# First row of layer 1 reworked: odd blocks multiplied unsplit in fp32 into a second sum, with a finer software-pipelined normalisation of x across VectorE, ScalarE and GpSimd

A Trainium2 kernel in raw Bass, reviewed for correctness before it was run.

## The reference

~~~python
import numpy as np
import jax
import jax.numpy as jnp
def _softmax(x, axis=-1):
    return jax.nn.softmax(x, axis=axis)
def _gelu(x):
    return jax.nn.gelu(x, approximate=True)
def _silu(x):
    return jax.nn.silu(x)
def _sigmoid(x):
    return jax.nn.sigmoid(x)
def _layernorm(x, axis=-1, eps=1e-05):
    m = jnp.mean(x, axis=axis, keepdims=True)
    v = jnp.var(x, axis=axis, keepdims=True)
    return (x - m) / jnp.sqrt(v + eps)
def _scatter_add(tgt, idx, src, axis=0):
    return tgt.at[idx].add(src)
def _segment_sum(src, seg, n):
    return jax.ops.segment_sum(src, seg, n)
kernel_name = 'mk_adj_preln_d2_adj_r2_2010b6'
def setup_inputs(seed: int=0):
    np.random.seed(seed)
    _w = jnp.asarray
    def _rec_inputs():
        import jax
        import jax.numpy as jnp
        _gk = jax.random.key(seed)
        x = -0.000929 + 1 * jax.random.normal(jax.random.fold_in(_gk, 1), (8192, 64), jnp.float32)
        _a = jax.random.bernoulli(jax.random.fold_in(_gk, 2), 0.000244141, (8192, 8192))
        _a = jnp.logical_or(_a, jnp.swapaxes(_a, -1, -2))
        _a = jnp.logical_or(_a, jnp.eye(8192, dtype=bool))
        _af = _a.astype(jnp.float32)
        _af = _af * jax.random.uniform(jax.random.fold_in(_gk, 3), (8192, 8192), jnp.float32, 0.05, 1)
        adj = _af
        return (x, adj)
    x, adj = _rec_inputs()
    def _L0_gnn_setup():
        import jax, jax.numpy as jnp
        import numpy as np
        P_DROP = 0.1
        key = jax.random.key(seed)
        k1, k2, k3 = jax.random.split(key, 3)
        N, D = (8192, 64)
        x = jax.random.normal(k1, (N, D), dtype=jnp.float32)
        adj = jax.random.uniform(k2, (N, N), dtype=jnp.float32)
        u = jax.random.uniform(k3, (N, D), dtype=jnp.float32)
        return {'x': x, 'adj': adj, 'u': u}
    _L0_gnn_all = _L0_gnn_setup()
    _L0_gnn_in = {k: v for k, v in _L0_gnn_all.items() if k in ('u',)}
    del _L0_gnn_all
    def _L1_gnn_setup():
        import jax, jax.numpy as jnp
        import numpy as np
        N = 8192
        F_IN = 64
        F_OUT = 64
        key = jax.random.key(seed)
        k1, k2, k3 = jax.random.split(key, 3)
        inp = jax.random.normal(k1, (N, F_IN), dtype=jnp.float32)
        adj = jax.random.uniform(k2, (N, N), dtype=jnp.float32)
        limit = np.sqrt(6.0 / (F_IN + F_OUT)).astype(np.float32)
        W = jax.random.uniform(k3, (F_IN, F_OUT), dtype=jnp.float32, minval=-limit, maxval=limit)
        b = jnp.zeros((F_OUT,), dtype=jnp.float32)
        return {'input': inp, 'adj': adj, 'W': W, 'b': b}
    _L1_gnn_all = _L1_gnn_setup()
    _L1_gnn_in = {k: v for k, v in _L1_gnn_all.items() if k in ('W', 'b')}
    del _L1_gnn_all
    return {'x': x, 'adj': adj, 'L0_gnn_u': _L0_gnn_in['u'], 'L1_gnn_W': _L1_gnn_in['W'], 'L1_gnn_b': _L1_gnn_in['b']}
def reference(x, adj, L0_gnn_u, L1_gnn_W, L1_gnn_b):
    import jax
    import jax.numpy as jnp
    def _L0_gnn_ref(x, adj, u):
        import jax, jax.numpy as jnp
        import numpy as np
        P_DROP = 0.1
        keep = (u >= P_DROP).astype(x.dtype)
        x_drop = x * keep / (1.0 - P_DROP)
        return jnp.matmul(adj, x_drop)
    def _L1_gnn_ref(input, adj, W, b):
        import jax, jax.numpy as jnp
        import numpy as np
        N = 8192
        F_IN = 64
        F_OUT = 64
        h = input @ W
        out = adj @ h + b
        return out
    h = jnp.maximum(_layernorm(x, axis=-1), 0.0)
    x = x + _L0_gnn_ref(h, adj, L0_gnn_u)
    h = jnp.maximum(_layernorm(x, axis=-1), 0.0)
    x = x + _L1_gnn_ref(h, adj, L1_gnn_W, L1_gnn_b)
    return x
_drawn_inputs = setup_inputs
def setup_inputs(seed=0):
    import zlib
    import numpy as np
    out = dict(_drawn_inputs(seed))
    spreads = {'L1_gnn_b': (0.0, 0.1)}
    factors = {}
    for name, (base, spread) in spreads.items():
        noise = np.random.default_rng([zlib.crc32(name.encode()), seed]).standard_normal(out[name].shape)
        drawn = base * np.exp(spread * noise) if base else spread * noise
        out[name] = jnp.asarray(drawn.astype(out[name].dtype))
    for name, factor in factors.items():
        out[name] = (out[name] * factor).astype(out[name].dtype)
    return out
~~~

## The kernel before

This version passed the check below.

~~~python
import concourse.bass as bass
from concourse import mybir
from contextlib import ExitStack
P = 128
N = 8192
D = 64
BLK = 512
BLOCKS = N // BLK
TILES = BLK // P
BAND = 2
SLOTS = 10
CHUNK_TILES = 2
CHUNKS = TILES // CHUNK_TILES
SPLIT_BUFS = 3
COPY_BUFS = 3
H2_BUFS = 3
SUM_BANKS = 6
ROW_BANKS = 2
LEAD = 5
LAST_STAGES = 2
GROUPS = [(0, 1), (1, 4), (4, 8), (8, 16)]
SCRATCH_SLOTS = 4
DROP = 0.1
EPS = 1e-05
class Unit:
    def __init__(self, kind, i, k):
        self.kind = kind
        self.i, self.k = i, k
class Sum:
    def __init__(self, kind, i):
        self.kind, self.i = kind, i
def order_of_units():
    units, row_end = [], {}
    seen = set()
    behind = []
    for s in range(BLOCKS + 1):
        split, whole, last = [], [], []
        if s < BLOCKS:
            split = [Unit("one", s, k) for k in range(s + BAND + 1, BLOCKS)]
            split += [Unit("one", s, k) for k in range(s, min(s + BAND + 1, BLOCKS))]
            whole = [Unit("both", s, k) for k in range(s)]
            whole, last = whole[:-1], whole[-1:]
            if s == 0:
                split.sort(key=lambda t: t.k)
        again = []
        for i in range(s - BAND - 1):
            if s >= BLOCKS - LAST_STAGES or i % 2 == s % 2:
                ks = [k for k in range(i + BAND + 1, s) if (i, k) not in seen]
                seen.update((i, k) for k in ks)
                again.append([Unit("two", i, k) for k in ks])
        kept = [[Unit("two", i, s - 1)] for i in range(max(0, s - 1 - BAND), s)] if s else []
        half = len(again) // 2
        second = kept[:1] + again[:half] + kept[1:2] + again[half:] + kept[2:]
        second = [q for q in second if q]
        if s == BLOCKS:
            for batch in behind + second:
                units += batch
            break
        now = second[:-1] if len(second) > 3 else second
        start = LEAD / (len(split) + len(whole) + len(now))
        mixed = [((n + 0.5) / len(split), [t]) for n, t in enumerate(split)]
        mixed += [(n / len(whole), [t]) for n, t in enumerate(whole)]
        mixed += [(start + (1 - start) * (n + 0.5) / len(now), batch) for n, batch in enumerate(now)]
        for batch in behind:
            units += batch
        for _, batch in sorted(mixed, key=lambda m: m[0]):
            units += batch
        units += last
        behind = second[len(now):]
        row_end[s] = max(n for n, t in enumerate(units) if t.i == s and t.kind != "two")
    return units, row_end
def plan():
    units, row_end = order_of_units()
    where = {}
    loads, sums = [], []
    last_use = {}
    for n, u in enumerate(units):
        u.n = n
        last_use[(u.i, u.k), u.kind == "two" and u.k > u.i + BAND] = n
    for n, u in enumerate(units):
        again = u.kind == "two" and u.k > u.i + BAND
        kept = u.kind == "two" and not again
        if kept:
            u.load = where[u.i, u.k]
        else:
            keep = u.kind == "one" and u.k <= u.i + BAND
            load = {"i": u.i, "k": u.k, "last": last_use[(u.i, u.k), False] if keep else n, "index": len(loads)}
            loads.append(load)
            where[u.i, u.k] = u.load = load
    free = [-1] * (SLOTS - SCRATCH_SLOTS) + [BLOCKS] * SCRATCH_SLOTS
    holder = [None] * SLOTS
    uses = [0] * SLOTS
    for load in loads:
        slot = min(range(SLOTS), key=lambda q: free[q])
        load["slot"], load["before"] = slot, holder[slot]
        uses[slot] += 1
        load["arrived"] = 16 * uses[slot]
        load["scratch"] = slot >= SLOTS - SCRATCH_SLOTS and holder[slot] is None
        holder[slot], free[slot] = load, load["last"]
    chunks = both = 0
    for u in units:
        u.first_chunk = chunks
        if u.kind == "both":
            both += 1
        else:
            chunks += CHUNKS
        u.chunks, u.boths = chunks, both
    open_sums = {}
    for u in units:
        if u.kind == "two":
            key = ("band", u.i) if u.k <= u.i + BAND else ("batch", u.i)
        else:
            key = (u.kind, u.i)
        if key[0] == "batch" and key in open_sums and units[open_sums[key].last + 1] is not u:
            del open_sums[key]
        if key not in open_sums:
            open_sums[key] = Sum(*key)
            open_sums[key].first = u.n
            sums.append(open_sums[key])
        u.sum = open_sums[key]
        u.sum.last = u.n
    results = []
    for s in sums:
        if s.kind in ("one", "both"):
            s.at = row_end[s.i]
        else:
            s.at = s.last
    for s, at in row_end.items():
        results.append({"at": at, "row": s, "sums": [q for q in sums if q.kind in ("one", "both") and q.i == s]})
    results += [{"at": q.at, "row": None, "i": q.i, "sums": [q]} for q in sums if q.kind not in ("one", "both")]
    results.sort(key=lambda r: r["at"])
    copies = 0
    for n, r in enumerate(results):
        r["index"] = n
        for q in sorted(r["sums"], key=lambda q: q.last):
            q.copy = copies
            q.result = n
            copies += 1
    bank_free = [(-1, None)] * SUM_BANKS
    for q in sorted(sums, key=lambda q: q.first):
        bank = min(range(SUM_BANKS), key=lambda b: bank_free[b][0])
        q.bank, q.before = bank, bank_free[bank][1]
        assert bank_free[bank][0] < q.first, "more open sums than banks"
        bank_free[bank] = (q.at, q)
    return units, loads, results
def bass_gnn(nc, x, adj, u, w, b, out):
    f32, f32r = mybir.dt.float32, mybir.dt.float32r
    ALU, ACT, AX = mybir.AluOpType, mybir.ActivationFunctionType, mybir.AxisListType
    units, loads, results = plan()
    last_result_of = {}
    for r in results:
        last_result_of[r["row"] if r["row"] is not None else r["i"]] = r["index"]
    copied = {q.copy: q for r in results for q in r["sums"]}
    last_h2_use = {t.k: t for t in units if t.kind == "two"}
    with ExitStack() as ctx:
        def sb(name, shape, dt=f32):
            return ctx.enter_context(nc.sbuf_tensor(name, shape, dt))
        def sem(name):
            return ctx.enter_context(nc.semaphore(name))
        blocks = sb("blocks", [P, SLOTS, TILES * BLK])
        adj_hi = sb("adj_hi", [P, SPLIT_BUFS, CHUNK_TILES * BLK], f32r)
        adj_lo = sb("adj_lo", [P, SPLIT_BUFS, CHUNK_TILES * BLK], f32r)
        xd_split = sb("xd_split", [P, N // P, 2 * D], f32r)
        pair = sb("pair", [P, N // P, 2 * D])
        h2_split = sb("h2_split", [P, H2_BUFS, TILES, 2 * D], f32r)
        rows = sb("rows", [P, N // P, D])
        sums_sb = sb("sums_sb", [P, COPY_BUFS, BLK])
        fold = sb("fold", [P, D])
        fold_w = sb("fold_w", [P, D])
        pair_w = sb("pair_w", [P, 2 * D])
        bias = sb("bias", [P, D])
        eps = sb("eps", [P, 1])
        total = sb("total", [P, N // P])
        square = sb("square", [P, N // P])
        dev = sb("dev", [P, N // P])
        total2 = sb("total2", [P, TILES])
        square2 = sb("square2", [P, TILES])
        dev2 = sb("dev2", [P, TILES])
        centred2 = sb("centred2", [P, TILES, D])
        squares2 = sb("squares2", [P, TILES, D])
        scratch = blocks[:, SLOTS - SCRATCH_SLOTS:SLOTS, :].rearrange("p s n -> p (s n)")
        u_sb = scratch[:, 0:N // P * D].rearrange("p (t d) -> p t d", d=D)
        centred = scratch[:, N // P * D:2 * N // P * D].rearrange("p (t d) -> p t d", d=D)
        banks = ctx.enter_context(nc.psum_tensor("banks", [P, SUM_BANKS, BLK], f32))
        row_banks = ctx.enter_context(nc.psum_tensor("row_banks", [P, ROW_BANKS, BLK], f32))
        block_arrived = [sem(f"block_arrived{n}") for n in range(SLOTS)]
        x_arrived = [sem(f"x_arrived{n}") for n in range(len(GROUPS))]
        u_arrived = [sem(f"u_arrived{n}") for n in range(len(GROUPS))]
        weights_arrived = sem("weights_arrived")
        cleared = sem("cleared")
        constants = sem("constants")
        x_step = sem("x_step")
        x_centred = sem("x_centred")
        x_squared = sem("x_squared")
        x_summed = sem("x_summed")
        x_dev = sem("x_dev")
        keep_ready = sem("keep_ready")
        keep_scaled = sem("keep_scaled")
        xd_ready = sem("xd_ready")
        xd_hi_ready = sem("xd_hi_ready")
        xd_split_ready = sem("xd_split_ready")
        adj_hi_ready = sem("adj_hi_ready")
        adj_lo_ready = sem("adj_lo_ready")
        chunk_used = sem("chunk_used")
        both_used = sem("both_used")
        sum_copied = sem("sum_copied")
        result_ready = sem("result_ready")
        result_used = sem("result_used")
        h2_step = sem("h2_step")
        h2_summed = sem("h2_summed")
        h2_dev = sem("h2_dev")
        h2_ready = sem("h2_ready")
        stored = sem("stored")
        block = ctx.enter_context(nc.Block())
        def wait_sum_complete(eng, q):
            t = units[q.last]
            if t.kind == "both":
                eng.wait_ge(both_used, t.boths)
            else:
                eng.wait_ge(chunk_used, t.chunks)
        def tiles_of(k):
            return slice(k * TILES, (k + 1) * TILES)
        @block.sync
        def _(sp):
            for load in loads:
                before = load["before"]
                if before is not None:
                    t = units[before["last"]]
                    if t.kind == "both":
                        sp.wait_ge(both_used, t.boths)
                    else:
                        sp.wait_ge(adj_lo_ready, t.chunks)
                elif load["scratch"]:
                    sp.wait_ge(xd_ready, len(GROUPS))
                sp.dma_start(blocks[:, load["slot"], :], adj[load["i"] * BLOCKS + load["k"], :, :])\
                    .then_inc(block_arrived[load["slot"]], 16)
            order = sorted(range(BLOCKS), key=lambda i: last_result_of[i])
            for i in order:
                sp.wait_ge(result_used, last_result_of[i] + 1)
                sp.dma_start(out[:, tiles_of(i), :], rows[:, tiles_of(i), :]).then_inc(stored, 16)
            sp.wait_ge(stored, 16 * BLOCKS)
        @block.gpsimd
        def _(pool):
            nc.gpsimd.memset(eps[:, :], EPS).then_inc(cleared, 1)
            nc.gpsimd.memset(fold[:, :], 0.0).then_inc(cleared, 1)
            nc.gpsimd.memset(pair_w[:, :], 0.0).then_inc(cleared, 1)
            pool.wait_ge(cleared, 3)
            nc.gpsimd.affine_select(out=fold[:, :], in_=fold[:, :], compare_op=ALU.not_equal, fill=1.0,
                                    base=0, pattern=[[-1, D]], channel_multiplier=1).then_inc(cleared, 1)
            nc.gpsimd.affine_select(out=pair_w[:, 0:D], in_=pair_w[:, 0:D], compare_op=ALU.not_equal, fill=1.0,
                                    base=0, pattern=[[-1, D]], channel_multiplier=1).then_inc(cleared, 1)
            pool.wait_ge(cleared, 5)
            nc.gpsimd.affine_select(out=fold[:, :], in_=fold[:, :], compare_op=ALU.not_equal, fill=1.0,
                                    base=-D, pattern=[[-1, D]], channel_multiplier=1).then_inc(constants, 1)
            pool.dma_start(pair_w[D:P, D:2 * D], w).then_inc(weights_arrived, 16)
            pool.dma_start(fold_w[0:D, :], w).then_inc(weights_arrived, 16)
            pool.dma_start(fold_w[D:P, :], w).then_inc(weights_arrived, 16)
            pool.dma_start(bias[:, :], b.rearrange("(a n) -> a n", a=1).to_broadcast([P, D]))\
                .then_inc(weights_arrived, 16)
            for g, (k0, k1) in enumerate(GROUPS):
                t = slice(k0 * TILES, k1 * TILES)
                pool.wait_ge(u_arrived[g], 16)
                nc.gpsimd.tensor_scalar(u_sb[:, t, :], u_sb[:, t, :], DROP, 1.0 / (1.0 - DROP),
                                        ALU.is_ge, ALU.mult).then_inc(keep_ready, 1)
        @block.scalar
        def _(act):
            for g, (k0, k1) in enumerate(GROUPS):
                t = slice(k0 * TILES, k1 * TILES)
                act.dma_start(rows[:, t, :], x[:, t, :]).then_inc(x_arrived[g], 16)
                act.dma_start(u_sb[:, t, :], u[:, t, :]).then_inc(u_arrived[g], 16)
            act.wait_ge(cleared, 1)
            def normalise(g):
                t = slice(GROUPS[g][0] * TILES, GROUPS[g][1] * TILES)
                act.wait_ge(x_centred, g + 1)
                nc.scalar.activation(pair[:, t, D:2 * D], centred[:, t, :], ACT.Square).then_inc(x_squared, 1)
                act.wait_ge(x_summed, g + 1)
                nc.scalar.activation(dev[:, t], square[:, t], ACT.Sqrt, bias=eps[:, 0:1], scale=1.0 / D)\
                    .then_inc(x_dev, 1)
                act.wait_ge(xd_ready, g + 1)
                nc.scalar.activation(xd_split[:, t, 0:D], pair[:, t, 0:D], ACT.Copy).then_inc(xd_hi_ready, 1)
            def split(t):
                act.wait_ge(block_arrived[t.load["slot"]], t.load["arrived"])
                for c in range(CHUNKS):
                    n = t.first_chunk + c
                    if n >= SPLIT_BUFS:
                        act.wait_ge(chunk_used, n - SPLIT_BUFS + 1)
                    nc.scalar.activation(adj_hi[:, n % SPLIT_BUFS, :],
                                         blocks[:, t.load["slot"], c * CHUNK_TILES * BLK:(c + 1) * CHUNK_TILES * BLK],
                                         ACT.Copy).then_inc(adj_hi_ready, 1)
            def copy_out(r):
                for q in sorted(r["sums"], key=lambda q: q.copy):
                    wait_sum_complete(act, q)
                    if q.copy >= COPY_BUFS:
                        act.wait_ge(result_ready, copied[q.copy - COPY_BUFS].result + 1)
                    nc.scalar.activation(sums_sb[:, q.copy % COPY_BUFS, :], banks[:, q.bank, :], ACT.Copy)\
                        .then_inc(sum_copied, 1)
            def deviation(s):
                act.wait_ge(h2_summed, s + 1)
                nc.scalar.activation(dev2[:, :], square2[:, :], ACT.Sqrt, bias=eps[:, 0:1], scale=1.0 / D)\
                    .then_inc(h2_dev, 1)
            for t in units + [None] * 3:
                at = t.n if t else at + 1
                if at in FIRST_UNIT_OF:
                    normalise(FIRST_UNIT_OF[at])
                if t and t.kind != "both":
                    split(t)
                for r in results:
                    if r["at"] + 1 == at:
                        copy_out(r)
                for r in results:
                    if r["at"] + 2 == at and r["row"] is not None:
                        deviation(r["row"])
        @block.vector
        def _(dve):
            steps = [0]
            def link(semaphore, instruction):
                steps[0] += 1
                instruction.then_inc(semaphore, 1)
                dve.wait_ge(semaphore, steps[0])
            def normalise(g):
                k0, k1 = GROUPS[g]
                t = slice(k0 * TILES, k1 * TILES)
                shape = [P, (k1 - k0) * TILES, D]
                dve.wait_ge(x_arrived[g], 16)
                link(x_step, nc.vector.tensor_reduce(total[:, t], rows[:, t, :], AX.X, ALU.add))
                link(x_step, nc.vector.tensor_scalar(total[:, t], total[:, t], -1.0 / D, None, ALU.mult))
                nc.vector.tensor_tensor(centred[:, t, :], rows[:, t, :], total[:, t].unsqueeze(2).to_broadcast(shape),
                                        ALU.add).then_inc(x_centred, 1)
                dve.wait_ge(x_squared, g + 1)
                nc.vector.tensor_reduce(square[:, t], pair[:, t, D:2 * D], AX.X, ALU.add).then_inc(x_summed, 1)
                dve.wait_ge(x_dev, g + 1)
                link(x_step, nc.vector.reciprocal(square[:, t], dev[:, t]))
                dve.wait_ge(keep_ready, g + 1)
                link(x_step, nc.vector.scalar_tensor_tensor(
                    out=centred[:, t, :], in0=centred[:, t, :], scalar=0.0,
                    in1=square[:, t].unsqueeze(2).to_broadcast(shape), op0=ALU.max, op1=ALU.mult))
                nc.vector.tensor_tensor(pair[:, t, 0:D], centred[:, t, :], u_sb[:, t, :], ALU.mult)\
                    .then_inc(xd_ready, 1)
                dve.wait_ge(xd_hi_ready, g + 1)
                nc.vector.tensor_tensor(xd_split[:, t, D:2 * D], pair[:, t, 0:D], xd_split[:, t, 0:D].bitcast(f32),
                                        ALU.subtract).then_inc(xd_split_ready, 1)
            def split(t):
                for c in range(CHUNKS):
                    n = t.first_chunk + c
                    dve.wait_ge(adj_hi_ready, n + 1)
                    nc.vector.tensor_tensor(adj_lo[:, n % SPLIT_BUFS, :],
                                            blocks[:, t.load["slot"], c * CHUNK_TILES * BLK:(c + 1) * CHUNK_TILES * BLK],
                                            adj_hi[:, n % SPLIT_BUFS, :].bitcast(f32), ALU.subtract)\
                        .then_inc(adj_lo_ready, 1)
            h2_steps = [0]
            def link2(instruction):
                h2_steps[0] += 1
                instruction.then_inc(h2_step, 1)
                dve.wait_ge(h2_step, h2_steps[0])
            def row_of_layer_1(r):
                s = r["row"]
                shape = [P, TILES, D]
                mine = rows[:, tiles_of(s), :]
                bank = row_banks[:, r["index"] % ROW_BANKS, :].rearrange("p (t e) -> p t e", e=2 * D)
                dve.wait_ge(result_ready, r["index"] + 1)
                link2(nc.vector.tensor_tensor(mine, mine, bank[:, :, 0:D], ALU.add))
                link2(nc.vector.tensor_reduce(total2[:, :], mine, AX.X, ALU.add))
                link2(nc.vector.tensor_scalar(total2[:, :], total2[:, :], -1.0 / D, None, ALU.mult))
                link2(nc.vector.tensor_tensor(centred2[:, :, :], mine, total2[:, :].unsqueeze(2).to_broadcast(shape),
                                              ALU.add))
                link2(nc.vector.tensor_tensor(squares2[:, :, :], centred2[:, :, :], centred2[:, :, :], ALU.mult))
                nc.vector.tensor_reduce(square2[:, :], squares2[:, :, :], AX.X, ALU.add).then_inc(h2_summed, 1)
                if s > 0:
                    link2(nc.vector.tensor_tensor(mine, mine, bank[:, :, D:2 * D], ALU.add))
                dve.wait_ge(weights_arrived, 64)
                nc.vector.tensor_tensor(mine, mine, bias[:, :].unsqueeze(1).to_broadcast(shape), ALU.add)\
                    .then_inc(result_used, 1)
                dve.wait_ge(h2_dev, s + 1)
                link2(nc.vector.reciprocal(square2[:, :], dev2[:, :]))
                h2 = pair[:, tiles_of(s), D:2 * D]
                split_h2 = h2_split[:, s % H2_BUFS, :, :]
                link2(nc.vector.scalar_tensor_tensor(
                    out=h2, in0=centred2[:, :, :], scalar=0.0,
                    in1=square2[:, :].unsqueeze(2).to_broadcast(shape), op0=ALU.max, op1=ALU.mult))
                if s >= H2_BUFS:
                    dve.wait_ge(chunk_used, last_h2_use[s - H2_BUFS].chunks)
                link2(nc.vector.tensor_copy(split_h2[:, :, 0:D], h2))
                nc.vector.tensor_tensor(split_h2[:, :, D:2 * D], h2, split_h2[:, :, 0:D].bitcast(f32),
                                        ALU.subtract).then_inc(h2_ready, 1)
            def part_of_layer_2(r):
                mine = rows[:, tiles_of(r["i"]), :]
                bank = row_banks[:, r["index"] % ROW_BANKS, 0:TILES * D].rearrange("p (t d) -> p t d", d=D)
                dve.wait_ge(result_ready, r["index"] + 1)
                if r["index"] >= 1:
                    dve.wait_ge(result_used, r["index"])
                nc.vector.tensor_tensor(mine, mine, bank, ALU.add).then_inc(result_used, 1)
            for t in units + [None] * 3:
                at = t.n if t else at + 1
                if at in FIRST_UNIT_OF:
                    normalise(FIRST_UNIT_OF[at])
                if t and t.kind != "both":
                    split(t)
                for r in results:
                    if r["at"] + 2 == at:
                        if r["row"] is not None:
                            row_of_layer_1(r)
                        else:
                            part_of_layer_2(r)
        @block.tensor
        def _(pe):
            def multiply(t):
                q = t.sum
                bank = banks[:, q.bank, :]
                first, last = t.n == q.first, t.n == q.last
                if first and q.before is not None:
                    pe.wait_ge(sum_copied, q.before.copy + 1)
                if t.kind == "one" and t.i == 0:
                    pe.wait_ge(xd_split_ready, GROUP_OF[t.k] + 1)
                if t.kind != "one":
                    pe.wait_ge(h2_ready, t.k + 1)
                if t.kind == "both":
                    pe.wait_ge(block_arrived[t.load["slot"]], t.load["arrived"])
                    for j in range(TILES):
                        done = nc.tensor.matmul(bank, pair[:, t.k * TILES + j, :],
                                                blocks[:, t.load["slot"], j * BLK:(j + 1) * BLK],
                                                start=first and j == 0, stop=last and j == TILES - 1)
                    done.then_inc(both_used, 1)
                    return
                for c in range(CHUNKS):
                    n = t.first_chunk + c
                    pe.wait_ge(adj_lo_ready, n + 1)
                    for jj in range(CHUNK_TILES):
                        j = c * CHUNK_TILES + jj
                        if t.kind == "one":
                            features = xd_split[:, t.k * TILES + j, :]
                        else:
                            features = h2_split[:, t.k % H2_BUFS, j, :]
                        cols = slice(jj * BLK, (jj + 1) * BLK)
                        nc.tensor.matmul(bank, features, adj_hi[:, n % SPLIT_BUFS, cols],
                                         start=first and j == 0, stop=False)
                        done = nc.tensor.matmul(bank, features, adj_lo[:, n % SPLIT_BUFS, cols],
                                                start=False, stop=last and j == TILES - 1)
                    done.then_inc(chunk_used, 1)
            def transpose_out(r):
                if r["index"] == 0:
                    pe.wait_ge(constants, 1)
                    pe.wait_ge(cleared, 5)
                    pe.wait_ge(weights_arrived, 64)
                if r["index"] >= ROW_BANKS:
                    pe.wait_ge(result_used, r["index"] - ROW_BANKS + 1)
                for q in r["sums"]:
                    pe.wait_ge(sum_copied, q.copy + 1)
                bank = row_banks[:, r["index"] % ROW_BANKS, :]
                of = {q.kind: sums_sb[:, q.copy % COPY_BUFS, :] for q in r["sums"]}
                for j in range(TILES):
                    cols = slice(j * P, (j + 1) * P)
                    if r["row"] is None:
                        [only] = of.values()
                        done = nc.tensor.matmul(bank[:, j * D:(j + 1) * D], only[:, cols], fold_w[:, :],
                                                start=True, stop=True)
                    else:
                        at = j * 2 * D
                        if "both" in of:
                            nc.tensor.matmul(bank[:, at:at + 2 * D], of["both"][:, cols], pair_w[:, :],
                                             start=True, stop=False)
                        done = nc.tensor.matmul(bank[:, at:at + D], of["one"][:, cols], fold[:, :],
                                                start="both" not in of, stop=True)
                done.then_inc(result_ready, 1)
            for t in units + [None] * 3:
                at = t.n if t else at + 1
                if t:
                    multiply(t)
                for r in results:
                    if r["at"] + 1 == at:
                        transpose_out(r)
FIRST_UNIT_OF = {k0 - 1 if k0 > 1 else k0: g for g, (k0, k1) in enumerate(GROUPS)}
GROUP_OF = {k: g for g, (k0, k1) in enumerate(GROUPS) for k in range(k0, k1)}
def kernel(x, adj, L0_gnn_u, L1_gnn_W, L1_gnn_b):
    import numpy as np
    import concourse.bacc as bacc
    from concourse.bass_utils import run_bass_kernel_spmd
    def by_partition(a):
        return np.ascontiguousarray(np.asarray(a).reshape(N // P, P, D).transpose(1, 0, 2))
    blocks = np.ascontiguousarray(
        np.asarray(adj).reshape(BLOCKS, BLK, BLOCKS, TILES, P).transpose(0, 2, 4, 3, 1)
    ).reshape(BLOCKS * BLOCKS, P, TILES * BLK)
    arrays = {"x": by_partition(x), "adj": blocks, "u": by_partition(L0_gnn_u),
              "w": np.ascontiguousarray(L1_gnn_W), "b": np.ascontiguousarray(L1_gnn_b)}
    nc = bacc.Bacc("TRN2", target_bir_lowering=False, num_devices=1)
    args = [nc.dram_tensor(f"in_{name}", a.shape, mybir.dt.from_np(a.dtype), kind="ExternalInput").ap()
            for name, a in arrays.items()]
    out = nc.dram_tensor("out", (P, N // P, D), mybir.dt.float32, kind="ExternalOutput").ap()
    bass_gnn(nc, *args, out)
    r = run_bass_kernel_spmd(nc, [{f"in_{name}": a for name, a in arrays.items()}], core_ids=[0])
    return np.ascontiguousarray(r.results[0]["out"].transpose(1, 0, 2)).reshape(N, D)
~~~

## The change

The opening row should start sooner and load ScalarE and VectorE less. The normalisation of x is cut into nine groups whose steps interleave with the adjacency splits, and the dropout mask is scaled by the reciprocal deviation on GpSimd, so that one VectorE instruction then applies relu, dropout and scale. Odd blocks of row 0 become "plain" units, multiplied directly in fp32 from `pair` and `blocks` into a 64-partition sum of their own. The transpose step adds that sum to the split sum through the top half of `fold`.

~~~diff
--- before.py
+++ after.py
@@ -17,15 +17,16 @@
 SUM_BANKS = 6
 ROW_BANKS = 2
 LEAD = 5
 LAST_STAGES = 2
-GROUPS = [(0, 1), (1, 4), (4, 8), (8, 16)]
+GROUPS = [(0, 1), (1, 2)] + [(k, k + 2) for k in range(2, BLOCKS, 2)]
 SCRATCH_SLOTS = 4
 DROP = 0.1
 EPS = 1e-05
 class Unit:
     def __init__(self, kind, i, k):
         self.kind = kind
+        self.unsplit = kind in ("plain", "both")
         self.i, self.k = i, k
 class Sum:
     def __init__(self, kind, i):
         self.kind, self.i = kind, i
@@ -40,9 +41,9 @@
             split += [Unit("one", s, k) for k in range(s, min(s + BAND + 1, BLOCKS))]
             whole = [Unit("both", s, k) for k in range(s)]
             whole, last = whole[:-1], whole[-1:]
             if s == 0:
-                split.sort(key=lambda t: t.k)
+                split = [Unit("plain" if k % 2 else "one", 0, k) for k in range(BLOCKS)]
         again = []
         for i in range(s - BAND - 1):
             if s >= BLOCKS - LAST_STAGES or i % 2 == s % 2:
                 ks = [k for k in range(i + BAND + 1, s) if (i, k) not in seen]
@@ -82,9 +83,9 @@
         kept = u.kind == "two" and not again
         if kept:
             u.load = where[u.i, u.k]
         else:
-            keep = u.kind == "one" and u.k <= u.i + BAND
+            keep = u.kind in ("one", "plain") and u.k <= u.i + BAND
             load = {"i": u.i, "k": u.k, "last": last_use[(u.i, u.k), False] if keep else n, "index": len(loads)}
             loads.append(load)
             where[u.i, u.k] = u.load = load
     free = [-1] * (SLOTS - SCRATCH_SLOTS) + [BLOCKS] * SCRATCH_SLOTS
@@ -96,16 +97,16 @@
         uses[slot] += 1
         load["arrived"] = 16 * uses[slot]
         load["scratch"] = slot >= SLOTS - SCRATCH_SLOTS and holder[slot] is None
         holder[slot], free[slot] = load, load["last"]
-    chunks = both = 0
+    chunks = unsplits = 0
     for u in units:
         u.first_chunk = chunks
-        if u.kind == "both":
-            both += 1
+        if u.unsplit:
+            unsplits += 1
         else:
             chunks += CHUNKS
-        u.chunks, u.boths = chunks, both
+        u.chunks, u.unsplits = chunks, unsplits
     open_sums = {}
     for u in units:
         if u.kind == "two":
             key = ("band", u.i) if u.k <= u.i + BAND else ("batch", u.i)
@@ -120,15 +121,15 @@
         u.sum = open_sums[key]
         u.sum.last = u.n
     results = []
     for s in sums:
-        if s.kind in ("one", "both"):
+        if s.kind in ("one", "plain", "both"):
             s.at = row_end[s.i]
         else:
             s.at = s.last
     for s, at in row_end.items():
-        results.append({"at": at, "row": s, "sums": [q for q in sums if q.kind in ("one", "both") and q.i == s]})
-    results += [{"at": q.at, "row": None, "i": q.i, "sums": [q]} for q in sums if q.kind not in ("one", "both")]
+        results.append({"at": at, "row": s, "sums": [q for q in sums if q.kind in ("one", "plain", "both") and q.i == s]})
+    results += [{"at": q.at, "row": None, "i": q.i, "sums": [q]} for q in sums if q.kind not in ("one", "plain", "both")]
     results.sort(key=lambda r: r["at"])
     copies = 0
     for n, r in enumerate(results):
         r["index"] = n
@@ -189,21 +190,23 @@
         weights_arrived = sem("weights_arrived")
         cleared = sem("cleared")
         constants = sem("constants")
         x_step = sem("x_step")
+        warm = sem("warm")
         x_centred = sem("x_centred")
         x_squared = sem("x_squared")
         x_summed = sem("x_summed")
         x_dev = sem("x_dev")
+        x_scale = sem("x_scale")
         keep_ready = sem("keep_ready")
         keep_scaled = sem("keep_scaled")
         xd_ready = sem("xd_ready")
         xd_hi_ready = sem("xd_hi_ready")
         xd_split_ready = sem("xd_split_ready")
         adj_hi_ready = sem("adj_hi_ready")
         adj_lo_ready = sem("adj_lo_ready")
         chunk_used = sem("chunk_used")
-        both_used = sem("both_used")
+        unsplit_used = sem("unsplit_used")
         sum_copied = sem("sum_copied")
         result_ready = sem("result_ready")
         result_used = sem("result_used")
         h2_step = sem("h2_step")
@@ -213,22 +216,25 @@
         stored = sem("stored")
         block = ctx.enter_context(nc.Block())
         def wait_sum_complete(eng, q):
             t = units[q.last]
-            if t.kind == "both":
-                eng.wait_ge(both_used, t.boths)
+            if t.unsplit:
+                eng.wait_ge(unsplit_used, t.unsplits)
             else:
                 eng.wait_ge(chunk_used, t.chunks)
         def tiles_of(k):
             return slice(k * TILES, (k + 1) * TILES)
         @block.sync
         def _(sp):
+            t = slice(0, GROUPS[0][1] * TILES)
+            sp.dma_start(rows[:, t, :], x[:, t, :]).then_inc(x_arrived[0], 16)
+            sp.dma_start(u_sb[:, t, :], u[:, t, :]).then_inc(u_arrived[0], 16)
             for load in loads:
                 before = load["before"]
                 if before is not None:
                     t = units[before["last"]]
-                    if t.kind == "both":
-                        sp.wait_ge(both_used, t.boths)
+                    if t.unsplit:
+                        sp.wait_ge(unsplit_used, t.unsplits)
                     else:
                         sp.wait_ge(adj_lo_ready, t.chunks)
                 elif load["scratch"]:
                     sp.wait_ge(xd_ready, len(GROUPS))
@@ -261,27 +267,36 @@
                 t = slice(k0 * TILES, k1 * TILES)
                 pool.wait_ge(u_arrived[g], 16)
                 nc.gpsimd.tensor_scalar(u_sb[:, t, :], u_sb[:, t, :], DROP, 1.0 / (1.0 - DROP),
                                         ALU.is_ge, ALU.mult).then_inc(keep_ready, 1)
+                pool.wait_ge(keep_ready, g + 1)
+                pool.wait_ge(x_scale, g + 1)
+                shape = [P, (k1 - k0) * TILES, D]
+                nc.gpsimd.tensor_tensor(u_sb[:, t, :], u_sb[:, t, :], square[:, t].unsqueeze(2).to_broadcast(shape),
+                                        ALU.mult).then_inc(keep_scaled, 1)
         @block.scalar
         def _(act):
-            for g, (k0, k1) in enumerate(GROUPS):
+            for g, (k0, k1) in list(enumerate(GROUPS))[1:]:
                 t = slice(k0 * TILES, k1 * TILES)
                 act.dma_start(rows[:, t, :], x[:, t, :]).then_inc(x_arrived[g], 16)
                 act.dma_start(u_sb[:, t, :], u[:, t, :]).then_inc(u_arrived[g], 16)
             act.wait_ge(cleared, 1)
-            def normalise(g):
+            def square_x(g):
                 t = slice(GROUPS[g][0] * TILES, GROUPS[g][1] * TILES)
                 act.wait_ge(x_centred, g + 1)
                 nc.scalar.activation(pair[:, t, D:2 * D], centred[:, t, :], ACT.Square).then_inc(x_squared, 1)
+            def deviation_x(g):
+                t = slice(GROUPS[g][0] * TILES, GROUPS[g][1] * TILES)
                 act.wait_ge(x_summed, g + 1)
                 nc.scalar.activation(dev[:, t], square[:, t], ACT.Sqrt, bias=eps[:, 0:1], scale=1.0 / D)\
                     .then_inc(x_dev, 1)
+            def xd_hi(g):
+                t = slice(GROUPS[g][0] * TILES, GROUPS[g][1] * TILES)
                 act.wait_ge(xd_ready, g + 1)
                 nc.scalar.activation(xd_split[:, t, 0:D], pair[:, t, 0:D], ACT.Copy).then_inc(xd_hi_ready, 1)
-            def split(t):
+            def split(t, chunks=range(CHUNKS)):
                 act.wait_ge(block_arrived[t.load["slot"]], t.load["arrived"])
-                for c in range(CHUNKS):
+                for c in chunks:
                     n = t.first_chunk + c
                     if n >= SPLIT_BUFS:
                         act.wait_ge(chunk_used, n - SPLIT_BUFS + 1)
                     nc.scalar.activation(adj_hi[:, n % SPLIT_BUFS, :],
@@ -291,19 +306,32 @@
                 for q in sorted(r["sums"], key=lambda q: q.copy):
                     wait_sum_complete(act, q)
                     if q.copy >= COPY_BUFS:
                         act.wait_ge(result_ready, copied[q.copy - COPY_BUFS].result + 1)
-                    nc.scalar.activation(sums_sb[:, q.copy % COPY_BUFS, :], banks[:, q.bank, :], ACT.Copy)\
+                    height = D if q.kind == "plain" else P
+                    nc.scalar.activation(sums_sb[0:height, q.copy % COPY_BUFS, :], banks[0:height, q.bank, :], ACT.Copy)\
                         .then_inc(sum_copied, 1)
             def deviation(s):
                 act.wait_ge(h2_summed, s + 1)
                 nc.scalar.activation(dev2[:, :], square2[:, :], ACT.Sqrt, bias=eps[:, 0:1], scale=1.0 / D)\
                     .then_inc(h2_dev, 1)
-            for t in units + [None] * 3:
+            nc.scalar.activation(dev[:, 0:1], eps[:, 0:1], ACT.Sqrt).then_inc(warm, 1)
+            act.wait_ge(warm, 1)
+            for g in range(len(GROUPS) + 1):
+                ahead = [t for t in units[:BLOCKS] if g and GROUP_OF[t.k] == g - 1 and not t.unsplit]
+                for t in ahead:
+                    split(t, [0])
+                if g < len(GROUPS):
+                    square_x(g)
+                for t in ahead:
+                    split(t, [1])
+                if g < len(GROUPS):
+                    deviation_x(g)
+                if g:
+                    xd_hi(g - 1)
+            for t in units[BLOCKS:] + [None] * 3:
                 at = t.n if t else at + 1
-                if at in FIRST_UNIT_OF:
-                    normalise(FIRST_UNIT_OF[at])
-                if t and t.kind != "both":
+                if t and not t.unsplit:
                     split(t)
                 for r in results:
                     if r["at"] + 1 == at:
                         copy_out(r)
@@ -316,32 +344,38 @@
             def link(semaphore, instruction):
                 steps[0] += 1
                 instruction.then_inc(semaphore, 1)
                 dve.wait_ge(semaphore, steps[0])
-            def normalise(g):
+            def tiles_of_group(g):
                 k0, k1 = GROUPS[g]
-                t = slice(k0 * TILES, k1 * TILES)
-                shape = [P, (k1 - k0) * TILES, D]
+                return slice(k0 * TILES, k1 * TILES), [P, (k1 - k0) * TILES, D]
+            def centre_x(g):
+                t, shape = tiles_of_group(g)
                 dve.wait_ge(x_arrived[g], 16)
                 link(x_step, nc.vector.tensor_reduce(total[:, t], rows[:, t, :], AX.X, ALU.add))
                 link(x_step, nc.vector.tensor_scalar(total[:, t], total[:, t], -1.0 / D, None, ALU.mult))
                 nc.vector.tensor_tensor(centred[:, t, :], rows[:, t, :], total[:, t].unsqueeze(2).to_broadcast(shape),
                                         ALU.add).then_inc(x_centred, 1)
+            def sum_squares_x(g):
+                t, _ = tiles_of_group(g)
                 dve.wait_ge(x_squared, g + 1)
                 nc.vector.tensor_reduce(square[:, t], pair[:, t, D:2 * D], AX.X, ALU.add).then_inc(x_summed, 1)
+            def scale_x(g):
+                t, _ = tiles_of_group(g)
                 dve.wait_ge(x_dev, g + 1)
-                link(x_step, nc.vector.reciprocal(square[:, t], dev[:, t]))
-                dve.wait_ge(keep_ready, g + 1)
-                link(x_step, nc.vector.scalar_tensor_tensor(
-                    out=centred[:, t, :], in0=centred[:, t, :], scalar=0.0,
-                    in1=square[:, t].unsqueeze(2).to_broadcast(shape), op0=ALU.max, op1=ALU.mult))
-                nc.vector.tensor_tensor(pair[:, t, 0:D], centred[:, t, :], u_sb[:, t, :], ALU.mult)\
-                    .then_inc(xd_ready, 1)
+                nc.vector.reciprocal(square[:, t], dev[:, t]).then_inc(x_scale, 1)
+            def drop_x(g):
+                t, _ = tiles_of_group(g)
+                dve.wait_ge(keep_scaled, g + 1)
+                nc.vector.scalar_tensor_tensor(out=pair[:, t, 0:D], in0=centred[:, t, :], scalar=0.0,
+                                               in1=u_sb[:, t, :], op0=ALU.max, op1=ALU.mult).then_inc(xd_ready, 1)
+            def xd_lo(g):
+                t, _ = tiles_of_group(g)
                 dve.wait_ge(xd_hi_ready, g + 1)
                 nc.vector.tensor_tensor(xd_split[:, t, D:2 * D], pair[:, t, 0:D], xd_split[:, t, 0:D].bitcast(f32),
                                         ALU.subtract).then_inc(xd_split_ready, 1)
-            def split(t):
-                for c in range(CHUNKS):
+            def split(t, chunks=range(CHUNKS)):
+                for c in chunks:
                     n = t.first_chunk + c
                     dve.wait_ge(adj_hi_ready, n + 1)
                     nc.vector.tensor_tensor(adj_lo[:, n % SPLIT_BUFS, :],
                                             blocks[:, t.load["slot"], c * CHUNK_TILES * BLK:(c + 1) * CHUNK_TILES * BLK],
@@ -388,13 +422,27 @@
                 dve.wait_ge(result_ready, r["index"] + 1)
                 if r["index"] >= 1:
                     dve.wait_ge(result_used, r["index"])
                 nc.vector.tensor_tensor(mine, mine, bank, ALU.add).then_inc(result_used, 1)
-            for t in units + [None] * 3:
+            for g in range(len(GROUPS) + 1):
+                ahead = [t for t in units[:BLOCKS] if g and GROUP_OF[t.k] == g - 1 and not t.unsplit]
+                if g < len(GROUPS):
+                    centre_x(g)
+                if g:
+                    scale_x(g - 1)
+                for t in ahead:
+                    split(t, [0])
+                if g < len(GROUPS):
+                    sum_squares_x(g)
+                if g:
+                    drop_x(g - 1)
+                for t in ahead:
+                    split(t, [1])
+                if g:
+                    xd_lo(g - 1)
+            for t in units[BLOCKS:] + [None] * 3:
                 at = t.n if t else at + 1
-                if at in FIRST_UNIT_OF:
-                    normalise(FIRST_UNIT_OF[at])
-                if t and t.kind != "both":
+                if t and not t.unsplit:
                     split(t)
                 for r in results:
                     if r["at"] + 2 == at:
                         if r["row"] is not None:
@@ -410,17 +458,20 @@
                 if first and q.before is not None:
                     pe.wait_ge(sum_copied, q.before.copy + 1)
                 if t.kind == "one" and t.i == 0:
                     pe.wait_ge(xd_split_ready, GROUP_OF[t.k] + 1)
-                if t.kind != "one":
+                if t.kind == "plain":
+                    pe.wait_ge(xd_ready, GROUP_OF[t.k] + 1)
+                if t.kind in ("both", "two"):
                     pe.wait_ge(h2_ready, t.k + 1)
-                if t.kind == "both":
+                if t.unsplit:
                     pe.wait_ge(block_arrived[t.load["slot"]], t.load["arrived"])
+                    width = D if t.kind == "plain" else 2 * D
                     for j in range(TILES):
-                        done = nc.tensor.matmul(bank, pair[:, t.k * TILES + j, :],
+                        done = nc.tensor.matmul(bank[0:width, :], pair[:, t.k * TILES + j, 0:width],
                                                 blocks[:, t.load["slot"], j * BLK:(j + 1) * BLK],
                                                 start=first and j == 0, stop=last and j == TILES - 1)
-                    done.then_inc(both_used, 1)
+                    done.then_inc(unsplit_used, 1)
                     return
                 for c in range(CHUNKS):
                     n = t.first_chunk + c
                     pe.wait_ge(adj_lo_ready, n + 1)
@@ -457,19 +508,21 @@
                         at = j * 2 * D
                         if "both" in of:
                             nc.tensor.matmul(bank[:, at:at + 2 * D], of["both"][:, cols], pair_w[:, :],
                                              start=True, stop=False)
+                        if "plain" in of:
+                            nc.tensor.matmul(bank[:, at:at + D], of["plain"][0:D, cols], fold[0:D, :],
+                                             start=True, stop=False)
                         done = nc.tensor.matmul(bank[:, at:at + D], of["one"][:, cols], fold[:, :],
-                                                start="both" not in of, stop=True)
+                                                start=len(of) == 1, stop=True)
                 done.then_inc(result_ready, 1)
             for t in units + [None] * 3:
                 at = t.n if t else at + 1
                 if t:
                     multiply(t)
                 for r in results:
                     if r["at"] + 1 == at:
                         transpose_out(r)
-FIRST_UNIT_OF = {k0 - 1 if k0 > 1 else k0: g for g, (k0, k1) in enumerate(GROUPS)}
 GROUP_OF = {k: g for g, (k0, k1) in enumerate(GROUPS) for k in range(k0, k1)}
 def kernel(x, adj, L0_gnn_u, L1_gnn_W, L1_gnn_b):
     import numpy as np
     import concourse.bacc as bacc
~~~

## The check

The check is the build for the chip, then a run in the instruction-level simulator with its race detector on. The run must end, and the outputs must be finite and agree with the reference within bounds. The ways it can end:

A. it passes
B. a data race: two accesses to the same memory (SBUF, PSUM or DRAM) that nothing orders, a PSUM bank conflict among them
C. a semaphore race: a wait that different increments can meet, or an increment or clear that is not ordered with a wait and can change what the wait sees
D. deadlock or hang: instructions wait on each other for ever, whether the build finds the cycle, the simulator stops, or the run times out
E. NaN or inf turns up in an output or on the way
F. wrong values: finite, but they differ from the reference by more than the check allows
G. a read of memory that was never written or still holds another tile's data, or an access out of bounds
H. the build refuses the kernel: no space, an operand or instruction that the hardware rules do not allow, or a check of the builder such as low-precision accumulation
I. the chip stops the program with an error

## The review, before the run

**Unit plan.** For s = 0 the lists `whole`, `again` and `kept` are empty. So `units[:BLOCKS]` is exactly row 0 with k = 0..15 and `row_end[0]` is 15. The later loops start at unit 16. The first result has `at` 15 and needs positions 16 (copy) and 17 (row work), so nothing is skipped.

**Split order.** Even units own chunks 2m and 2m+1. ScalarE and VectorE both issue `split(t, [0])` and then `split(t, [1])` once per group, so `adj_hi_ready` and `adj_lo_ready` still count in chunk order.

**Deadlock in the interleaving (least trusted place).**
- Unit 2m (m ≥ 1) is in group m+1 and is split at g = m+2. Its second chunk waits for `chunk_used` ≥ 2m-1, the first chunk of unit 2m-2.
- That unit needs `xd_split_ready` from group m (group 0 when m = 1), which comes at g = m+1 or earlier. No wait points forward.
- Within one g, VectorE runs centre(g), scale(g-1), split 0, sum(g), drop(g-1), split 1, lo(g-1). ScalarE runs split 0, square(g), split 1, deviation(g), hi(g-1). Each wait is met by an earlier step of the other engine.
- GpSimd needs `x_scale` g+1, issued by VectorE before it asks for `keep_scaled` g+1.

**Block slots.** Loads 0, 1 and 2 are kept, so slots 3 to 5 rotate over k = 3..15. Load 2m (m ≥ 3) reuses the slot of plain unit 2m-3. That unit finishes once g = m is done, before the split of unit 2m at g = m+2. SP waits on `unsplit_used` there, which PE raises after the last matmul.

**Kept plain block (0,1).** SP later waits on `adj_lo_ready` of its "two" unit. That covers the earlier PE read too: ScalarE's split of that unit waits for a `chunk_used` count reached long after unit 1, and PE runs in order.

**Scratch slots.** `u_sb` and `centred` are last read by `drop_x`. SP waits `xd_ready` ≥ `len(GROUPS)` = 9, which is the number of increments. Group 0's x and u are issued by SP ahead of any such wait.

**Normalisation data.**
- `square` goes reduce, Sqrt read, reciprocal, GpSimd read, ordered by `x_summed`, `x_dev` and `x_scale`.
- The Trainium skill, "VectorE: DVE Perf Modes", says program order alone does not make a same-engine read after write safe. `drop_x` reads VectorE's own `centred`, but the chain `x_centred`, `x_squared`, `x_summed`, `x_dev`, `x_scale`, `keep_scaled` orders it.
- GpSimd waits on its own `keep_ready` before the in-place multiply.
- The warm-up write of `dev[:, 0:1]` is fenced by `warm`, and `eps` by `cleared`.

**PE reads.** Plain units wait on `xd_ready` for their group. Rows after 0 read `xd_split` without a wait, but unit 14 has already waited for `xd_split_ready` ≥ 9, which covers the odd tiles as well.

**PSUM.** Row 0 now holds two sum banks over units 0 to 15, both free for units from 16 on. The bank assertion counts open sums, and that count does not change later. In the row bank each j issues plain with `start=True` and then one with `start=len(of) == 1`, which is False. The Trainium skill, "PSUM — Partial Sum Buffer", says a first matmul clears the written bits of the whole bank. Each j's pair is complete before the next start, so no sum is lost.

**Uninitialised reads.** Plain matmuls write only `bank[0:64]`. The copy uses `height = D`, and the transpose reads `of["plain"][0:D, cols]` against `fold[0:D, :]`. Partitions 64 to 127 of that bank and buffer are not read.

**Copy buffers.** Row 0 takes copies 0 and 1, row 1 takes 2 and 3. Copy 3 waits for result 0, which PE produces at unit 16. Later copy numbers shift by one and keep the same relative waits.

**Numerics.** max(centred, 0) times (keep / 0.9 times 1/deviation) equals the reference. `fold[0:D]` is the identity, and the plain product is full fp32, as the "both" units already are.

**Build.** Semaphores total about 55, SBUF allocations are unchanged, and GpSimd touches only SBUF. The removed `FIRST_UNIT_OF`, `both_used` and `boths` have no remaining users.

Chances: A 92, B 2, C 1, D 2, E 0.5, F 1, G 0.5, H 1, I 0.
Forecast: A

## The result

The version passed the check.

## Why

The check passed, so the build, the orderings and the values held. No variant with a part removed was run. Each slip below is reasoned from the code and marked not run.

**Interleaved splits.** Chunk n waits on `act.wait_ge(chunk_used, n - SPLIT_BUFS + 1)`.
- The second chunk of even unit 2m is number 2m+1, so it needs `chunk_used` ≥ 2m-1. That is the first chunk of unit 2m-2.
- For m ≥ 2 PE must pass that unit's `xd_split_ready` wait for group m. `xd_lo(m)` comes at the end of trip g = m+1, and unit 2m is split in trip m+2. For m = 1 the wait is for group 0, even earlier.
- Had `xd_lo` been moved a trip or more behind the splits, PE could have waited for features while ScalarE waited for PE (not run).

**The kept plain block.** Block (0,1) is multiplied as "plain" and read again by a later "two" unit. `keep = u.kind in ("one", "plain") and u.k <= u.i + BAND` holds its slot until then. With the old condition the slot would be free after unit 1, and the later unit could have read another block (not run).

**Slot reuse behind plain units.** In row 0, loads 0 to 2 are held and slots 3 to 5 rotate, so load k follows load k-3.
- For a plain predecessor SP takes `sp.wait_ge(unsplit_used, t.unsplits)`, which PE raises after its last matmul.
- Plain units add nothing to `chunks`. An `adj_lo_ready` wait there would count only earlier splits and could pass before PE had read the block (not run).

**Scratch.** The scratch slots start with a `free` value of 16, so no row-0 load takes one. The first load into a scratch slot waits on `sp.wait_ge(xd_ready, len(GROUPS))`, which is 9, and `drop_x` raises it nine times. That instruction is the last reader of `centred` and `u_sb`.

**`square` and `u_sb`.**
- VectorE reduces into `square`, ScalarE reads it, and VectorE overwrites it with the reciprocal after `x_dev`.
- GpSimd reads it after `pool.wait_ge(x_scale, g + 1)`, and VectorE continues after `keep_scaled`.
- Without the `x_scale` wait GpSimd could have multiplied by the sum of squares (not run).
- `xd_lo` reads what `drop_x` wrote on the same engine. The order runs through `xd_ready`, ScalarE and `xd_hi_ready`.

**The two sums of row 0.**
- Plain matmuls write 64 partitions. `height = D if q.kind == "plain" else P` and `of["plain"][0:D, cols]` read only those. A full-height copy would have read PSUM that was never written (not run).
- In the transpose the plain matmul starts the group, and the "one" matmul uses `start=len(of) == 1`, which is False for two sums.
- The old `"both" not in of` would be True in row 0, and the second matmul would have overwritten the plain part (not run).

**Values.** Max(centred, 0) times the scaled mask equals the old product up to rounding. `fold[0:D, :]` is an identity.

**Not settled.** The size of the error against the bound, the time saved, and how much slack each wait has are not shown.

## On a chip

The simulator pass does not show that the opening row is faster on a chip: the page "SBUF — State Buffer" of the Trainium skill says a VectorE instruction with two SBUF inputs and a GpSimd instruction that reads SBUF block one another on the shared port, which could eat into the new overlap. No chip run is shown, so real timing and results there are open.

## The review in hindsight

The forecast was right. The deciding step was the count for the interleaved splits. It placed unit 2m in group m+1, split it at g = m+2, took the wait as `chunk_used` ≥ 2m-1, and found that the features needed for it come "at g = m+1 or earlier". Checking the step order of both engines inside one trip then closed the place it trusted least.

The second useful step was following the kept plain block to its later reader. PE's read of it is not named in SP's `adj_lo_ready` wait, and the review found the order through `chunk_used` instead. It also read the new `start` flag against the set of sums in row 0.

One argument is thin. On the banks it says that "The bank assertion counts open sums, and that count does not change later" without listing the sums open in later rows. The claim is sound, since only row 0 gains a sum, and the assertion would have stopped the build had more sums been open than there are banks.

## What to carry to other kernels

When a new kind of work is added to a planned kernel, look at every test that names the old kinds: how long a buffer is kept, which semaphore releases it, how many partitions are copied, and which matmul starts an accumulation group. When loops are pipelined across engines, write each wait as a trip number and check that its producer sits in an earlier trip, or earlier in the same trip. As the review noted, program order alone does not make a same-engine read after write safe on VectorE, so find the chain of semaphores for those as well.
